# A change to a kernel

A Trainium2 kernel in Tile for eight cores. Each change is traced through the code before it is run; then its result is given, and at the end why.

## The inputs

From the reference program:

~~~python
kernel_name = 'mk_hybrid_d1_jaxref_r8_e5d653'
~~~

The reference program's inputs, by name, type and shape, before any split over the cores:

~~~text
L0_attn_a_x: bfloat16 [4, 1024, 128]
L0_attn_a_qkv_w: bfloat16 [384, 128]
L0_attn_a_qkv_b: bfloat16 [384]
L0_attn_a_out_w: bfloat16 [128, 128]
L0_attn_a_out_b: bfloat16 [128]
L0_attn_b_Wq_down: bfloat16 [128, 1024]
L0_attn_b_Wk_down: bfloat16 [128, 1024]
L0_attn_b_Wv_down: bfloat16 [128, 1024]
L0_attn_b_Wq_up_c: bfloat16 [64, 4]
L0_attn_b_Wq_up_e: bfloat16 [64, 4]
L0_attn_b_Wk_up_c: bfloat16 [64, 4]
L0_attn_b_Wk_up_e: bfloat16 [64, 4]
L0_attn_b_Wv_up: bfloat16 [64, 8]
L0_attn_b_Wc: bfloat16 [128, 128]
L0_ffn_W_exp: bfloat16 [128, 512]
L0_ffn_b_exp: bfloat16 [512]
L0_ffn_up_weights: bfloat16 [9, 256, 2, 2]
L0_ffn_up_bias: bfloat16 [512]
L0_ffn_down_weights: bfloat16 [9, 256, 2, 2]
L0_ffn_W_con: bfloat16 [512, 128]
L0_ffn_b_con: bfloat16 [128]
L0_ffn_down_bias: bfloat16 [128]
~~~

## The kernel

This version passes the check below. Parts that the changes do not touch are left out, as marked.

~~~python
import math
import ml_dtypes
import numpy as np
from concourse import bass, mybir
from concourse.libnrt import (
    TRN2_NUM_CORES_PER_NODE,
    PhysicalAddress,
    get_dma_mask_from_physical,
    logical_to_physical_core_id,
)
from concourse.kernels.custom_comms.operand import DstId, remote_transfer
F32 = mybir.dt.float32
BF = mybir.dt.bfloat16
ALU = mybir.AluOpType
ACTF = mybir.ActivationFunctionType
NODE = TRN2_NUM_CORES_PER_NODE
BF_NP = ml_dtypes.bfloat16
NBS = (3, 2)
CHUNKS = [[0, 1], [2], [3]]
OFFSET = 60.0
ALL8 = ("core_a", "core_b", "hbm")
def input_shard_spec():
    return {
        "L0_attn_b_Wq_down": (None, ALL8),
        "L0_attn_b_Wk_down": (None, ALL8),
        "L0_attn_b_Wv_down": (None, ALL8),
        "L0_ffn_W_exp": (ALL8, None),
        "L0_ffn_W_con": (None, ALL8),
    }
def _bf(a):
    return np.ascontiguousarray(np.asarray(a, dtype=np.float32).astype(BF_NP))
def _consts():
    c = {}
    ident = np.eye(128)
# ... lines 35 to 101 left out
def _phys(logical, node):
    return logical_to_physical_core_id(logical, node, trn_type="TRN2")
# ... lines 104 to 108 left out
    pa = PhysicalAddress.from_phys(pd)
# ... lines 110 to 121 left out
def kernel(tc, ins, outs):
    nc = tc.nc
    C = _consts()
    dram = {k: nc.inline_tensor(v, name="c_" + k) for k, v in C.items()}
    G8 = [list(range(8))]
    v, sc, pe, gp = nc.vector, nc.scalar, nc.tensor, nc.gpsimd
# ... lines 128 to 130 left out
    with es:
# ... lines 132 to 138 left out
        def ct(name, shape, dt=BF):
            return cp.tile(shape, dt, name=name)
        def misc(dt=F32):
            return psM.tile([128, 512 if dt == F32 else 1024], dt, name="misc", tag="misc")
        def big(i):
            return psS[i].tile([128, NBS[i], 512], F32, name="S%d" % i, tag="S")
# ... lines 145 to 147 left out
        X = ct("X", [128, 2, 4, 128])
        xv = x[:, :, :].rearrange("b (T a c r) d -> b c a r T d", T=4, a=2, c=2, r=64)
        sel = ct("sel", [128, 1152])
        qkvw = ct("qkvw", [128, 3, 128])
        nc.sync.dma_start(out=qkvw[:], in_=ins["L0_attn_a_qkv_w"][:, :].rearrange("(i p) d -> p i d", p=128))
        sc.dma_start(out=sel[:, 0:640], in_=dram["sel"][:, 0:640])
        for s_, eng, pid in ((0, nc.sync, pid_s), (1, sc, pid_a)):
            cidx = pid % 2 if s_ == 0 else 1 - pid % 2
            for a in range(2):
                src = xv[bass.ds(pid // 2, 1), bass.ds(cidx, 1), a].rearrange("o u r T d -> (o u r) T d")
                eng.dma_start(out=X[64 * a : 64 * a + 64, s_], in_=src)
        pc = pid_s % 2
        ident = sel[:, 0:128]
        selsg = lambda g: sel[:, 128 + 128 * g : 256 + 128 * g]
        selg = lambda g: sel[:, 640 + 128 * g : 768 + 128 * g]
        brow = ct("brow", [1, 384])
        sc.dma_start(out=brow[:], in_=ins["L0_attn_a_qkv_b"][:].unsqueeze(0))
        cols = ct("cols", [128, 8], F32)
        sc.dma_start(out=cols[:], in_=dram["cols"][:, :])
        tab = ct("tab", [128, 1536])
        nc.sync.dma_start(out=tab[:], in_=dram["tab"][:, :].rearrange("(c p) f -> c p f", c=2)[bass.ds(pc, 1)].rearrange("o p f -> (o p) f"))
        dtab = ct("dtab", [128, 17, 64])
        nc.sync.dma_start(
            out=dtab[:],
            in_=dram["dtab"][:, :].rearrange("(c p) (h q) -> c p h q", c=2, h=17)[bass.ds(pc, 1)].rearrange("o p h q -> (o p) h q"),
        )
        bw = ct("bw", [64, 2, 7, 4, 4])
        bw2 = ct("bw2", [128, 2, 2, 2, 4])
        for i, n in enumerate(("L0_ffn_up_weights", "L0_ffn_down_weights")):
            w = ins[n][:, :, :, :]
            nc.sync.dma_start(out=bw[:, i], in_=w[0:7].rearrange("s (c m) i j -> m s c (i j)", m=64))
            nc.sync.dma_start(out=bw2[:, i], in_=w[7:9].rearrange("s (c m) i j -> m s c (i j)", m=128))
        bsel = ct("bsel", [64, 7, 2, 128])
        nc.sync.dma_start(out=bsel[:], in_=dram["bsel"][:, :].rearrange("p (s b q) -> p s b q", s=7, b=2))
        wdn = ct("wdn", [128, 3, 128])
        for i, n in enumerate("qkv"):
            nc.sync.dma_start(out=wdn[:, i, :], in_=ins["L0_attn_b_W%s_down" % n][:, :])
        wexp = ct("wexp", [17, 512])
        nc.sync.dma_start(out=wexp[0:16, :], in_=ins["L0_ffn_W_exp"][:, :])
        nc.sync.dma_start(out=wexp[16:17, :], in_=ins["L0_ffn_b_exp"][:].unsqueeze(0))
        wcon = ct("wcon", [128, 4, 16])
        nc.sync.dma_start(out=wcon[:], in_=ins["L0_ffn_W_con"][:, :].rearrange("(c p) d -> p c d", p=128))
        ups = ct("ups", [128, 24])
        for half in range(2):
            for i, (n, w) in enumerate((("Wq_up_c", 4), ("Wq_up_e", 4), ("Wk_up_c", 4), ("Wk_up_e", 4), ("Wv_up", 8))):
                nc.sync.dma_start(out=ups[64 * half : 64 * half + 64, 4 * i : 4 * i + w], in_=ins["L0_attn_b_" + n][:, :])
        upr = ct("upr", [4, 128])
        nc.sync.dma_start(out=upr[:], in_=ins["L0_ffn_up_bias"][:].rearrange("(c p) -> c p", p=128))
        outw = ct("outw", [128, 128])
        nc.sync.dma_start(out=outw[:], in_=ins["L0_attn_a_out_w"][:, :])
        rows = ct("rows", [1, 3, 128])
        for i, n in enumerate(("L0_attn_a_out_b", "L0_ffn_b_con", "L0_ffn_down_bias")):
            nc.sync.dma_start(out=rows[:, i, :], in_=ins[n][:].unsqueeze(0))
        nc.sync.dma_start(out=sel[:, 640:1152], in_=dram["sel"][:, 640:1152])
        wc = ct("wc", [128, 128])
        nc.sync.dma_start(out=wc[:], in_=ins["L0_attn_b_Wc"][:, :])
        trig = ct("trig", [128, 2, 1024], F32)
        tsrc = dram["trig"][:, :].rearrange("(c p) f -> c p f", c=2)
        for h in range(16):
            nc.sync.dma_start(out=trig[8 * h : 8 * h + 8], in_=tsrc[bass.ds(pc, 1)].rearrange("o p (k t) -> (o p) k t", k=2))
        nhalf = ct("nhalf", [128, 8], F32)
        gp.memset(nhalf[:], -0.5)
        ones = ct("ones", [1, 128])
        gp.memset(ones[:], 1.0)
        warm = ct("warm", [128, 1], F32)
        v.memset(warm[:], 0.0)
        sc.activation(warm[:], warm[:], ACTF.Exp)
        WE = ct("WE", [128, 2, 16, 32])
        v.memset(WE[:], 0.0)
        brc = ct("brc", [1, 640])
        gp.memset(brc[:], 0.0)
        vA = ct("vA", [128, 8, 16, 9])
        vB = ct("vB", [128, 8, 16, 9])
        gp.memset(vA[:, :, :, 8:9], 1.0)
        cut = 128 * CHUNKS[-1][0]
        fins = [ct("fin0", [128, 8, cut]), ct("fin1", [128, 8, 528 - cut])]
        good = ct("good", [128, 2, 16], F32)
        gp.memset(good[:], 1.0)
        def ln_stats(src, n, tag):
            st = wk.tile([128, n, 6], F32, name="st" + tag)
            mv = wk.tile([128, n, 2], F32, name="mv" + tag)
            ve = wk.tile([128, n], F32, name="ve" + tag)
            rs = wk.tile([128, n], F32, name="rs" + tag)
            for i in range(n):
                v.bn_stats(st[:, i, :], src[i])
            for i in range(n):
                v.bn_aggr(mv[:, i, :], st[:, i, :])
            v.tensor_scalar(ve[:], mv[:, :, 1], 1e-5, None, ALU.add)
            gp.tensor_tensor(rs[:], ve[:], nhalf[:, 0:n], op=ALU.pow)
            return mv, rs
        def gen_layernorm(src, n, dst, tag):
            mv, rs = ln_stats([src[:, i, :] for i in range(n)], n, tag)
            yield
            for i in range(n):
                v.tensor_scalar(dst[:, i, :], src[:, i, :], mv[:, i, 0:1], rs[:, i : i + 1], ALU.subtract, ALU.mult)
        def to_feature_major(src, n, dst):
            ps = misc(BF)
            for i in range(n):
                pe.transpose(ps[:, i * 128 : (i + 1) * 128], src[:, i, :], ident)
            v.tensor_copy(dst, ps[:, 0 : n * 128])
        order = es.enter_context(ExitStack())
# ... lines 249 to 258 left out
        ps = misc(BF)
        for i in range(3):
            pe.transpose(ps[:, i * 128 : (i + 1) * 128], qkvw[:, i, :], ident)
        psv = ps[:, 0:384].rearrange("p (h t d) -> p t h d", h=16, t=3)
        r8 = 1.0 / math.sqrt(8.0)
        for t in range(3):
            v.tensor_scalar(wT[:, t, :].rearrange("p (h d) -> p h d", h=16), psv[:, t], r8 if t == 1 else 1.0, None, ALU.mult)
        for t in range(2):
            gp.tensor_copy(WE[:, t, :, 0:8], wT[:, t, :].rearrange("p (h d) -> p h d", h=16))
        Z = ct("Z", [128, 2, 2, 256])
        qc = ct("qc", [128, 512])
        prod = ct("prod", [128, 512])
        def norm_half(hf, mv, rs):
            xn = wk.tile([128, 2, 2, 128], BF, name="xn")
            nm = wk.tile([128, 2], F32, name="nm")
            v.scalar_tensor_tensor(nm[:], mv[:, 2:4, 0], -1.0, rs[:, 2:4], op0=ALU.mult, op1=ALU.mult)
            for i in range(2):
                v.tensor_scalar(xn[:, 0, i], X[:, 0, 2 * hf + i], mv[:, i, 0:1], rs[:, i : i + 1], ALU.subtract, ALU.mult)
                sc.activation(xn[:, 1, i], X[:, 1, 2 * hf + i], ACTF.Identity, bias=nm[:, i : i + 1], scale=rs[:, 2 + i : 3 + i])
            ps = misc(BF)
            for i in range(4):
                pe.transpose(ps[:, i * 128 : (i + 1) * 128], xn[:, i // 2, i % 2], ident)
            v.tensor_copy(Z[:, hf].rearrange("p s t -> p (s t)"), ps[:, 0:512])
        def stats_half(hf):
            return ln_stats([X[:, s_, 2 * hf + i] for s_ in range(2) for i in range(2)], 4, "x")
        def products(hf):
            c0 = 256 * hf
            ps, ps2 = misc(), misc()
            pe.matmul(ps[:, 0:256], wT[:, 0, :], Z[:, hf, 0], start=True, stop=True)
            pe.matmul(ps2[:, 0:256], wT[:, 1, :], Z[:, hf, 0], start=True, stop=True)
            v.tensor_scalar(qc[:, c0 : c0 + 256], ps[:, 0:256], bcol[:, 4:5], None, ALU.add)
            v.tensor_tensor(prod[:, c0 : c0 + 256], ps2[:, 0:256], qc[:, c0 : c0 + 256], op=ALU.mult)
        def prep_q(g, hf):
            ps = misc()[:, 0:256]
            c0, c1 = 256 * hf, 256 * hf + 256
            pe.matmul(ps, WE[:, 0, 4 * g : 4 * g + 4, :].rearrange("p h e -> p (h e)"), Z[:, hf, 0], start=True, stop=False)
            pe.matmul(ps, selsg(g), prod[:, c0:c1], start=False, stop=True)
            v.scalar_tensor_tensor(qlo[g][:, c0:c1], ps, bcol[:, g : g + 1], tab[:, c0:c1], op0=ALU.add, op1=ALU.add)
            v.tensor_scalar(qno[g][:, c0:c1], qlo[g][:, c0:c1], cols[:, 1:2], None, ALU.mult)
            v.tensor_scalar(qup[g][:, c0:c1], qlo[g][:, c0:c1], cols[:, 0:1], None, ALU.mult)
        def prep_k(g, half, h0, h1):
            n = 256 * (h1 - h0)
            ps = misc()[:, 0:n]
            for hf in range(h0, h1):
                o = 256 * (hf - h0)
                pe.matmul(
                    ps[:, o : o + 256], WE[:, 1, 4 * g : 4 * g + 4, :].rearrange("p h e -> p (h e)"), Z[:, hf, half], start=True, stop=True, skip_group_check=True
                )
            o = 512 + 512 * half + 256 * h0
            v.scalar_tensor_tensor(
                kA[g][:, 4 * h0 : 4 * h1, half, :],
                tab[:, o : o + n].rearrange("p (k r) -> p k r", r=64),
                cols[:, 4 + g : 5 + g],
                ps.rearrange("p (k r) -> p k r", r=64),
                op0=ALU.mult,
                op1=ALU.add,
            )
        def value_mm(ps, o, wv, zo_, zt_):
            pe.matmul(ps[0:64, o : o + 128], zo_, wv, start=True, stop=True, skip_group_check=True)
            pe.matmul(ps[64:128, o : o + 128], zt_, wv, start=True, stop=True, skip_group_check=True)
        def prep_v(hf):
            ps = misc()
            for kb in range(4):
                value_mm(ps, kb * 128, wT[:, 2, :], Z[:, hf, 0, 64 * kb : 64 * kb + 64], Z[:, hf, 1, 64 * kb : 64 * kb + 64])
            v.tensor_copy(vA[:, 4 * hf : 4 * hf + 4, :, 0:8], ps[:].rearrange("p (k h d) -> p k h d", h=16, d=8))
        def gen_prep(g):
            for half in range(2):
                prep_k(g, half, 0, 2)
                yield
            prep_q(g, 0)
            yield
        def gen_prep2():
            for g in range(4):
                prep_q(g, 1)
                yield
        mv0 = stats_half(0)
        bsrc = brow[:].rearrange("o (h t d) -> o t h d", h=16, t=3)
        bvr = ct("bvr", [1, 128])
        gp.tensor_copy(brc[:, 0:512].rearrange("o (h e) -> o h e", h=16)[:, :, 0:8], bsrc[:, 0])
        gp.tensor_copy(brc[:, 512:640].rearrange("o (h d) -> o h d", h=16), bsrc[:, 0])
        gp.tensor_copy(bvr[:].rearrange("o (h d) -> o h d", h=16), bsrc[:, 2])
        bcol = ct("bcol", [128, 6], F32)
        norm_half(0, *mv0)
        ps = misc()
        for t in range(6):
            lt = brc[:, 128 * t : 128 * t + 128] if t < 5 else bvr[:]
            pe.matmul(ps[:, t : t + 1], lt, ones[:, 0:1], start=True, stop=True, skip_group_check=True)
        v.tensor_copy(bcol[:], ps[:, 0:6])
        products(0)
        prep_k(0, 0, 0, 1)
        prep_k(0, 1, 0, 1)
        prep_q(0, 0)
        mv1 = stats_half(1)
        def rest_of_start():
            prep_v(0)
            norm_half(1, *mv1)
            prep_k(0, 0, 1, 2)
            prep_k(0, 1, 1, 2)
            prep_v(1)
            products(1)
        class Part:
            pass
        seq = []
        def make_parts(ci, causal):
            qts = CHUNKS[ci]
            total = sum(min(128, 128 * qt + 128 - 64 * kb) for qt in qts for kb in range(2 * qt + 2)) if causal else 4096
            limit = min(512, -(-total // (-(-total // 512)) // 64) * 64)
            banks, cur, used = [], [], 0
            for kb in range(8):
                for qt in qts:
                    lo, hi = 128 * qt, 128 * qt + 128
                    if causal:
                        lo = max(lo, 64 * kb)
                        if lo >= hi:
                            continue
                    if used + hi - lo > limit:
                        banks.append((cur, used))
                        cur, used = [], 0
                    cur.append((kb, lo, hi, used))
                    used += hi - lo
            banks.append((cur, used))
            info = []
            for slots, w in banks:
                runs, diags = [], []
                for kb, lo, hi, o in slots:
                    for t in range(lo // 64, hi // 64):
                        src = 3 if causal else (1 if t < kb else 2 if t == kb else 0)
                        oo = o + 64 * t - lo
                        r = runs[-1] if runs else None
# ... lines 388 to 414 left out
        def emit_qk(p):
            p.S = big(p.si)
            nr = max(len(e[2][2]) for e in p.ent)
            for ri in range(nr):
                for bi, (h, b, (slots, w, runs, diags)) in enumerate(p.ent):
                    if ri >= len(runs):
                        continue
                    kb, src, lo, hi, o = runs[ri]
                    g, r0 = h // 4, 32 * (h % 4)
                    qop = (qlo, qup, qno, qB)[src][g]
                    kop = (kB if p.causal else kA)[g]
                    pe.matmul(
                        p.S[:, bi, o : o + hi - lo],
                        kop[r0 : r0 + 32, kb].rearrange("p a r -> p (a r)"),
                        qop[r0 : r0 + 32, lo:hi],
                        start=(ri == 0),
                        stop=(ri == len(runs) - 1),
                        skip_group_check=True,
                    )
        def emit_exp(p):
            n = len(p.ent)
            p.P = pp.tile([128, NBS[0], 512], BF, name="P", tag="P")
            i = 0
            while i < n:
                j = i + 1
                w = p.ent[i][2][1]
                while j < n and p.ent[j][2][1] == w:
                    j += 1
                sc.activation(p.P[:, i:j, 0:w], p.S[:, i:j, 0:w], ACTF.Exp)
                i = j
            i = 0
            while i < n:
                j = i + 1
                while j < n and p.ent[j][1] == p.ent[i][1] and p.ent[j][0] == p.ent[j - 1][0] + 1:
                    j += 1
                h0 = p.ent[i][0]
                for o in p.ent[i][2][3]:
                    pd = p.P[:, i:j, o : o + 64]
                    if p.causal:
                        v.tensor_tensor(pd, pd, dtab[:, 16:17, :].to_broadcast([128, j - i, 64]), op=ALU.min)
                    else:
                        v.tensor_tensor(pd, pd, dtab[:, h0 : h0 + j - i, :], op=ALU.mult)
                i = j
# ... lines 458 to 475 left out
        def new_acc():
            acc = psA.tile([128, 512], F32, name="acc", tag="acc")
            v.memset(acc[:], 0.0)
            return acc
        def normalise(n, acc):
            av = acc[:, 0 : n * 144].rearrange("p (t h e) -> p t h e", t=n, h=16)
            rec = wk.tile([128, n, 16], F32, name="rec")
            v.reciprocal(rec[:], av[:, :, :, 8])
            for lim, op in ((1e30, ALU.is_le), (1e-30, ALU.is_ge)):
                v.scalar_tensor_tensor(good[:, 0:n], av[:, :, :, 8], lim, good[:, 0:n], op0=op, op1=ALU.mult)
            ao = wk.tile([128, n, 16, 8], BF, name="ao")
            for i in range(n):
                v.tensor_tensor(ao[:, i], av[:, i, :, 0:8], rec[:, i, :].unsqueeze(2).to_broadcast([128, 16, 8]), op=ALU.mult)
            return ao
        def gen_project(n, ao, wo, base_x, out_x):
            aT = wk.tile([128, n * 128], BF, name="aT")
            to_feature_major(ao[:].rearrange("p t h d -> p t (h d)"), n, aT[:])
            yield
            ps = misc()
            for i in range(n):
                pe.matmul(ps[:, i * 128 : (i + 1) * 128], aT[:, i * 128 : (i + 1) * 128], wo, start=True, stop=True, skip_group_check=True)
            v.tensor_tensor(out_x, ps[:, 0 : n * 128].rearrange("p (t d) -> p t d", t=n), base_x, op=ALU.add)
# ... lines 498 to 500 left out
        ab = ct("ab", [128, 128], F32)
        def gen_bias():
            ps = misc(BF)
            pe.transpose(ps[:, 0:128], outw[:], ident)
            v.tensor_copy(woT[:], ps[:, 0:128])
            bvb = ct("bvb", [128, 128])
            v.tensor_copy(bvb[:], bcol[:, 5:6].to_broadcast([128, 128]))
            yield
            ps = misc()
            pe.matmul(ps[:, 0:128], ones[:], rows[:, 1, :], start=True, stop=False, skip_group_check=True)
            pe.matmul(ps[:, 0:128], ones[:], rows[:, 2, :], start=False, stop=True, skip_group_check=True)
            v.tensor_copy(fb[:], ps[:, 0:128])
            yield
            ps = misc()
            pe.matmul(ps[:, 0:128], bvb[:], woT[:], start=True, stop=False, skip_group_check=True)
            pe.matmul(ps[:, 0:128], ones[:], rows[:, 0, :], start=False, stop=True, skip_group_check=True)
            v.tensor_copy(ab[:], ps[:, 0:128])
            gp.tensor_tensor(xb[:], X[:, 0], ab[:].unsqueeze(1).to_broadcast([128, 4, 128]), op=ALU.add)
            yield
        F = {}
        def gen_fold():
# ... lines 522 to 543 left out
            yu = wk.tile([128, 4, 17], F32, name="yu")
            v.tensor_copy(yu[:], ps[:, 0:128].rearrange("p (c f) -> p c f", c=4)[:, :, 0:17])
            yd = wk.tile([128, 4, 16], F32, name="yd")
# ... lines 547 to 578 left out
            for step in range(9):
                t1s = []
                for u in range(2):
                    s = step if u == 0 else 8 - step
                    t1 = wk.tile([128, 4, ws[u]], F32, name="t1%d" % u)
# ... lines 584 to 586 left out
                for u in range(2):
                    s = step if u == 0 else 8 - step
                    if s < 7:
                        st = 2**s
                        yp = wk.tile([128, 4, ws[u]], F32, name="yp%d" % u)
# ... lines 592 to 599 left out
                    elif s == 7:
                        yps.append([(ys[u][:, 1 - c :: 2, :], slice(c, 4, 2)) for c in range(2)])
                    else:
                        yps.append([(ys[u][:, 2 - 2 * c : 4 - 2 * c, :], slice(2 * c, 2 * c + 2)) for c in range(2)])
                yield
                t2s = []
                for u in range(2):
                    s = step if u == 0 else 8 - step
                    t2 = wk.tile([128, 4, ws[u]], F32, name="t2%d" % u)
                    for src, cs in yps[u]:
                        b_ = dco[:, u, s, cs, 1].unsqueeze(2).to_broadcast([128, src.shape[1], ws[u]])
                        v.tensor_tensor(t2[:, cs, :], src, b_, op=ALU.mult)
                    t2s.append(t2)
                for u in range(2):
                    yn = wk.tile([128, 4, ws[u]], F32, name="yn%d" % u)
                    gp.tensor_tensor(yn[:], t1s[u][:], t2s[u][:], op=ALU.add)
                    ys[u] = yn
                yield
            yu, yd = ys
            v.tensor_copy(mine[:, 80:144].rearrange("p (c f) -> p c f", c=4), yu[:, :, 0:16])
            v.tensor_copy(mine[:, 144:208].rearrange("p (c f) -> p c f", c=4), yd[:])
            beff = ct("beff", [128, 4], F32)
            ps = misc(BF)
            pe.transpose(ps[:, 0:4], upr[:], ident[0:4, 0:4])
            v.tensor_tensor(beff[:], yu[:, :, 16], ps[:, 0:4], op=ALU.add)
            allw = ct("allw", [128, 8, 208])
            with tc.collective(replica_groups=G8, shared_outs=[allw[:]], sems=1, stream="w") as cc:
                inc = cc.remote_dma_broadcast_einops(allw[:], mine[:], remote_sem=cc.sems[0], repeat="R p f -> S p R f")
                cc.wait_inc(cc.sems[0], inc, acquire=[allw[:]])
            wB = ct("wB", [128, 5, 128])
            for i in range(5):
                gp.tensor_copy(wB[:, i, :].rearrange("p (r f) -> p r f", r=8), allw[:, :, 16 * i : 16 * i + 16])
            wup = ct("wup", [128, 512])
            wupT = ct("wupT", [128, 4, 128])
            wdnE = ct("wdnE", [128, 4, 128])
            for cidx in range(4):
                gp.tensor_copy(wupT[:, cidx, :].rearrange("p (r f) -> p r f", r=8), allw[:, :, 80 + 16 * cidx : 96 + 16 * cidx])
                gp.tensor_copy(wdnE[:, cidx, :].rearrange("p (r f) -> p r f", r=8), allw[:, :, 144 + 16 * cidx : 160 + 16 * cidx])
            F.update(wB=wB, wdnE=wdnE, beff=beff, wup=wup)
            for _ in range(4):
                yield
            ps = misc(BF)
            for cidx in range(4):
                pe.transpose(ps[:, cidx * 128 : cidx * 128 + 128], wupT[:, cidx, :], ident)
            v.tensor_copy(wup[:], ps[:, 0:512])
            yield
        def gen_ffn(xin, n, out):
            xfb = wk.tile([128, n, 128], F32, name="xfb")
            gp.tensor_tensor(xfb[:], xin, fb[:].unsqueeze(1).to_broadcast([128, n, 128]), op=ALU.add)
            xn = wk.tile([128, n, 128], BF, name="fxn")
            yield from gen_layernorm(xin, n, xn, "f")
            yield
            zf = wk.tile([128, n * 128], BF, name="fz")
            to_feature_major(xn, n, zf[:])
            yield
            hp = w1.tile([128, 4, n * 128], F32, name="hp")
            hT = wk.tile([128, 4, n * 128], BF, name="hT")
            nc_ = 512 // (128 * n)
            nc_ = 1 if nc_ == 1 else 4 // n
            for c in range(0, 4, nc_):
                ps = misc()
                for i in range(nc_):
                    o = i * n * 128
                    pe.matmul(
                        ps[:, o : o + n * 128], F["wup"][:, (c + i) * 128 : (c + i) * 128 + 128], zf[:], start=True, stop=True, skip_group_check=True
                    )
                v.tensor_tensor(
                    hp[:, c : c + nc_, :],
                    ps[:, 0 : nc_ * n * 128].rearrange("p (c t) -> p c t", c=nc_),
                    F["beff"][:, c : c + nc_].unsqueeze(2).to_broadcast([128, nc_, n * 128]),
                    op=ALU.add,
                )
                yield
            sc.activation(hT[:], hp[:], ACTF.Gelu)
            yield
            ps = misc()
            for i in range(n):
                for cidx in range(4):
                    pe.matmul(
                        ps[:, i * 128 : i * 128 + 128],
                        hT[:, cidx, i * 128 : i * 128 + 128],
                        F["wdnE"][:, cidx, :],
                        start=(cidx == 0),
                        stop=(cidx == 3),
                        skip_group_check=True,
                    )
            v.tensor_tensor(out, ps[:, 0 : n * 128].rearrange("p (t d) -> p t d", t=n), xfb[:], op=ALU.add)
        nC = len(CHUNKS)
        zBo = ct("zBo", [128, 512])
        zBt = [ct("zBt%d" % i, [128, 128 * len(q)]) for i, q in enumerate(CHUNKS)]
        x1 = ct("x1", [128, 4, 128], F32)
        x2 = ct("x2", [128, 4, 128], F32)
        x3 = ct("x3", [128, 4, 128], F32)
        xout = ct("xout", [128, 528])
        def rope(z, wi, tc_, ts_, o):
            n = o.shape[-1]
            ps = misc()
            pa, pr = ps[:, 0:256], ps[:, 256:512]
            pe.matmul(pa[:, :n], F["wB"][:, wi, :], z, start=True, stop=True, skip_group_check=True)
            pe.matmul(pr[:, :n], F["wB"][:, wi + 1, :], z, start=True, stop=True, skip_group_check=True)
            t1 = wk.tile([128, 256], F32, name="rt1")
            t2 = wk.tile([128, 256], F32, name="rt2")
            sh = lambda ap: ap[:, :n] if len(tc_.shape) == 2 else ap[:, :n].rearrange("p (i c r) -> p i c r", c=2, r=64)
            v.tensor_tensor(sh(t1), sh(pa), tc_, op=ALU.mult)
            v.tensor_tensor(sh(t2), sh(pr), ts_, op=ALU.mult)
            v.tensor_tensor(o, t1[:, :n], t2[:, :n], op=ALU.add)
        def gen_middle(ci, ao):
            qts = CHUNKS[ci]
            n = len(qts)
            a, b = qts[0], qts[-1] + 1
            c0, c1 = 128 * a, 128 * b
            w = c1 - c0
            need("bias")
            yield from gen_project(n, ao, woT[:], xb[:, a:b, :], x1[:, a:b, :])
            need("fold")
            yield from gen_ffn(x1[:, a:b, :], n, x2[:, a:b, :])
            xn = wk.tile([128, n, 128], BF, name="fxn")
            yield from gen_layernorm(x2[:, a:b, :], n, xn, "f")
            yield
            to_feature_major(xn, n, zBo[:, c0:c1])
            other = zBt[ci]
            with tc.collective(replica_groups=G8, shared_outs=[other[:]], sems=1, stream="z%d" % ci) as cc:
                for arm in tc.SwitchCoreId([mybir.EngineType.Pool], n=2 * NODE):
                    ne = _send(tc, cc, arm, (arm.logical % 8) ^ 1, zBo[:, c0:c1], other[:])
                cc.wait_inc(cc.sems[0], ne, acquire=[other[:]])
            yield
            qcb, kob, ktb = (wk.tile([128, 256], BF, name=nm_)[:, 0:w] for nm_ in ("qcb", "kob", "ktb"))
            rope(zBo[:, c0:c1], 0, trig[:, 0, c0:c1], trig[:, 1, c0:c1], qcb)
            yield
            rope(zBo[:, c0:c1], 2, trig[:, 0, c0:c1], trig[:, 1, c0:c1], kob)
            prb = wk.tile([128, 256], BF, name="prb")
# ... lines 731 to 733 left out
            def exp_k(src, half):
                for g in range(0, 4, ng):
                    ps = misc()
                    for i in range(ng):
                        pe.matmul(ps[:, i * w : i * w + w], selg(g + i), src, start=True, stop=True, skip_group_check=True)
                    v.tensor_scalar(
                        kBall[:, g : g + ng, c0 // 64 : c1 // 64, half, :],
                        ps[:].rearrange("p (g k r) -> p g k r", g=ng, r=64),
                        cols[:, 2:3],
                        None,
                        ALU.add,
                    )
                    yield
            yield from exp_k(kob, 0)
            for g in range(0, 4, ng):
                ps = misc()
                for i in range(ng):
                    pe.matmul(ps[:, i * w : i * w + w], selg(g + i), qcb, start=True, stop=False, skip_group_check=True)
                    pe.matmul(ps[:, i * w : i * w + w], selsg(g + i), prb[:, :w], start=False, stop=True, skip_group_check=True)
                v.tensor_scalar(qBall[:, g : g + ng, c0:c1], ps[:].rearrange("p (g q) -> p g q", g=ng), cols[:, 3:4], None, ALU.add)
                yield
            rope(other[:], 2, trig[:, 0, 512 + c0 : 512 + c1], trig[:, 1, 512 + c0 : 512 + c1], ktb)
            yield
            for k0 in range(2 * a, 2 * b, 4):
                k1 = min(k0 + 4, 2 * b)
                ps = misc()
                for kb in range(k0, k1):
                    value_mm(ps, (kb - k0) * 128, F["wB"][:, 4, :], zBo[:, 64 * kb : 64 * kb + 64], other[:, 64 * kb - c0 : 64 * kb - c0 + 64])
                v.tensor_copy(vB[:, k0:k1, :, 0:8], ps[:, 0 : 128 * (k1 - k0)].rearrange("p (k h d) -> p k h d", h=16, d=8))
                yield
            yield from exp_k(ktb, 1)
        def gen_last_project(ci, ao):
            qts = CHUNKS[ci]
            n = len(qts)
            a, b = qts[0], qts[-1] + 1
            yield from gen_project(n, ao, wc[:], x2[:, a:b, :], x3[:, a:b, :])
        def gen_last(ci, a, b):
# ... lines 771 to 775 left out
            yield from gen_ffn(x3[:, a:b, :], n, xout[:, 128 * a : 128 * b].rearrange("p (t d) -> p t d", d=128))
            fin = fins[ci == nC - 1]
            with tc.collective(replica_groups=G8, shared_outs=[fin[:]], sems=1, stream="f%d" % ci) as cc:
                for arm in tc.SwitchCoreId([mybir.EngineType.Pool], n=2 * NODE):
                    r = arm.logical % 8
                    _send(tc, cc, arm, 0, xout[:, e0:e1], fin[:, r])
                    if r == 0:
                        lg = arm.logical % NODE
                        node = arm.node_id_4 & 1
                        total = 0
                        for s in range(8):
                            total += bin(get_dma_mask_from_physical(_phys(lg + s, node), _phys(lg, node))).count("1")
                        cc.wait_inc(cc.sems[0], total, acquire=[fin[:]])
            ov = outs[0][:, :, :].rearrange("b (T a c r) d -> c a T r b d", T=4, a=2, c=2, r=64)
            fv = fin[:, :, 0 : n * 128].rearrange("p (b c) (T d) -> p c T b d", c=2, d=128)
            lastc = ci == nC - 1
            for c_ in range(2):
                for a_ in range(2):
                    for T in range(a, b):
                        eng = sc if lastc and a_ else nc.sync
                        eng.dma_start(out=ov[c_, a_, T], in_=fv[64 * a_ : 64 * a_ + 64, c_, T - a])
        lanes = (deque(), deque())
        done = set()
        def step(lane):
            while lanes[lane]:
                name, gen = lanes[lane][0]
                try:
                    next(gen)
                    return True
                except StopIteration:
                    done.add(name)
                    lanes[lane].popleft()
            return False
        def need(name):
            while name not in done:
                (lane,) = [i for i in range(2) if any(q == name for q, _ in lanes[i])]
                step(lane)
        parts = []
        for causal in (False, True):
            for ci in range(nC):
                ps_ = make_parts(ci, causal)
                for p in ps_:
                    if causal:
                        p.need.append("mid%d" % ci)
                    else:
                        for h, _, _ in p.ent:
                            if h >= 4:
                                p.need.append("prep%d" % (h // 4))
                        if ci:
                            p.need.append("prep_q2")
                parts += ps_
        for g in range(1, 4):
            lanes[0].append(("prep%d" % g, gen_prep(g)))
        lanes[0].append(("prep_q2", gen_prep2()))
        lanes[1].append(("fold", gen_fold()))
        lanes[1].append(("bias", gen_bias()))
        emitted = 0
        def ahead(i):
            nonlocal emitted
            while emitted < len(parts) and emitted <= i:
                for nm_ in parts[emitted].need:
                    need(nm_)
                emit_qk(parts[emitted])
                emitted += 1
        ahead(1)
        rest_of_start()
        pending = []
        def flush():
            while pending:
                p = pending.pop(0)
                emit_pv(p, p.acc)
                if p.last:
                    ao = normalise(len(CHUNKS[p.ci]), p.acc)
                    if p.causal:
                        lanes[1].append(("proj%d" % p.ci, gen_last_project(p.ci, ao)))
                        if p.ci == nC - 2:
                            lanes[1].append(("last%d" % p.ci, gen_last(p.ci, 0, CHUNKS[p.ci][-1] + 1)))
                        elif p.ci == nC - 1:
                            lanes[1].append(("last%d" % p.ci, gen_last(p.ci, CHUNKS[p.ci][0], 4)))
                    else:
                        lane = 0 if len(lanes[0]) <= len(lanes[1]) else 1
                        lanes[lane].append(("mid%d" % p.ci, gen_middle(p.ci, ao)))
        for t, p in enumerate(parts):
            if any(q.startswith("mid") and q not in done for q in p.need):
                flush()
            ahead(t)
            if p.first:
                flush()
                acc = new_acc()
            p.acc = acc
            emit_exp(p)
            nxt = t + 2
            if nxt < len(parts) and all(q in done or not q.startswith("mid") for q in parts[nxt].need):
                ahead(nxt)
            flush()
            pending.append(p)
            if t == 12:
                for fin in fins:
                    gp.memset(fin[:], 1.0)
                gp.memset(vB[:, :, :, 8:9], 1.0)
            step(0)
            step(1)
        flush()
        while step(0) or step(1):
            pass
        order.close()
        bad = ct("bad", [1, 1], mybir.dt.int32)
        okp = ct("okp", [128, 1])
        onec = ct("onec", [128, 1])
        gp.memset(onec[:], 1.0)
        v.tensor_reduce(okp[:], fins[1][:, :, 512 - cut : 528 - cut], axis=mybir.AxisListType.XY, op=ALU.min)
        ps = misc()
        pe.matmul(ps[0:1, 0:1], okp[:], onec[:], start=True, stop=True)
        v.tensor_scalar(bad[:], ps[0:1, 0:1], 127.5, None, ALU.is_lt)
        flag = nc.values_load(bad[0:1, 0:1], min_val=0, max_val=1)
        def run(gen):
            for _ in gen:
                pass
        def safe_attention(qC, kC, V, causal, O):
            with tc.For_i(0, 16) as h:
                pick = wk.tile([128, 8], BF, name="pick")
                v.tensor_copy(pick[:], ident[:, bass.ds(h * 8, 8)])
                sl = wk.tile([128, 1], F32, name="slope")
                v.tensor_copy(sl[:], slopes[:, bass.ds(h, 1)])
                Vh = wk.tile([128, 8, 8], BF, name="Vh")
                v.tensor_copy(Vh[:], V[:, :, bass.ds(h * 8, 8)])
                for src, dst in ((qC, qh), (kC, kh)):
                    for c in range(2):
                        ps = misc()
                        pe.matmul(ps[0:8, :], pick[:], src[:, 512 * c : 512 * c + 512], start=True, stop=True)
                        v.tensor_copy(dst[:, 512 * c : 512 * c + 512], ps[0:8, :])
                Oh = wk.tile([128, 8, 8], BF, name="Oh")
                for i in range(8):
                    S = big(i % 2)
                    for c in range(2):
                        pe.matmul(S[:, c, :], qh[:, 128 * i : 128 * i + 128], kh[:, 512 * c : 512 * c + 512], start=True, stop=True)
                    Sv = S[:, 0:2, :].rearrange("p c k -> p (c k)")
                    o = 896 - 128 * i
                    sb = w1.tile([128, 1024], F32, name="sb")
                    if causal:
                        v.tensor_tensor(sb[:], Sv, later[:, o : o + 1024], op=ALU.add)
                    else:
                        v.scalar_tensor_tensor(sb[:], far[:, o : o + 1024], sl[:], Sv, op0=ALU.mult, op1=ALU.add)
                    mx = wk.tile([128, 1], F32, name="mx")
                    v.tensor_reduce(mx[:], sb[:], axis=mybir.AxisListType.X, op=ALU.max)
                    v.tensor_scalar(mx[:], mx[:], -1.0, None, ALU.mult)
                    P = w1.tile([128, 1024], BF, name="Ps")
                    den = wk.tile([128, 1], F32, name="den")
                    sc.activation(P[:], sb[:], ACTF.Exp, bias=mx[:], accum_out=den[:])
                    ps = misc(BF)
                    for kb in range(8):
                        pe.transpose(ps[:, 128 * kb : 128 * kb + 128], P[:, 128 * kb : 128 * kb + 128], ident)
                    PT = w1.tile([128, 8, 128], BF, name="PT")
                    v.tensor_copy(PT[:].rearrange("p k q -> p (k q)"), ps[:])
                    po = misc()
                    for kb in range(8):
                        pe.matmul(po[:, 0:8], PT[:, kb, :], Vh[:, kb, :], start=(kb == 0), stop=(kb == 7))
                    v.reciprocal(den[:], den[:])
                    v.tensor_scalar(Oh[:, i, :], po[:, 0:8], den[:], None, ALU.mult)
                v.tensor_copy(O[:, :, bass.ds(h * 8, 8)], Oh[:])
        def safe_z(src, zT):
            for i in range(0, 8, 2):
                xn = wk.tile([128, 2, 128], BF, name="sxn")
                run(gen_layernorm(src[:, i : i + 2, :], 2, xn, "f"))
                to_feature_major(xn, 2, zT[:, 128 * i : 128 * i + 256])
        def safe_values(zT, wv, V):
            for i in range(8):
                ps = misc()
                pe.matmul(ps[:, 0:128], zT[:, 128 * i : 128 * i + 128], wv, start=True, stop=True)
                v.tensor_copy(V[:, i, :], ps[:, 0:128])
        def safe_out(O, wo, src, dst, bias):
            for i in range(0, 8, 2):
                run(gen_project(2, O[:, i : i + 2, :].rearrange("p t (h d) -> p t h d", d=8), wo, src[:, i : i + 2, :], dst[:, i : i + 2, :]))
                if bias is not None:
                    v.tensor_tensor(dst[:, i : i + 2, :], dst[:, i : i + 2, :], bias[:].unsqueeze(1).to_broadcast([128, 2, 128]), op=ALU.add)
        with tc.If(flag != 0):
# ... lines 952 to 960 left out
            xs = ct("xs", [128, 8, 128])
            zT = ct("zT", [128, 1024])
            qC = ct("qC", [128, 1024])
            kC = ct("kC", [128, 1024])
            V = ct("V", [128, 8, 128])
            O = ct("O", [128, 8, 128])
            y = [ct("y%d" % i, [128, 8, 128], F32) for i in range(2)]
            yo = ct("yo", [128, 8, 128])
            with tc.For_i(0, 4) as b:
                nc.sync.dma_start(out=xs[:], in_=x[:, :, :].rearrange("b (i p) d -> b p i d", p=128)[bass.ds(b, 1)].rearrange("o p i d -> (o p) i d"))
                safe_z(xs, zT)
                for c in range(2):
                    cs = slice(512 * c, 512 * c + 512)
                    ps = misc()
                    pe.matmul(ps[:], wT[:, 0, :], zT[:, cs], start=True, stop=True)
                    v.tensor_scalar(qC[:, cs], ps[:], bcol[:, 4:5], None, ALU.add)
                    ps = misc()
                    pe.matmul(ps[:], wT[:, 1, :], zT[:, cs], start=True, stop=True)
                    v.tensor_copy(kC[:, cs], ps[:])
                safe_values(zT, wT[:, 2, :], V)
                safe_attention(qC, kC, V, False, O)
                safe_out(O, woT[:], xs, y[0], ab)
                for i in range(0, 8, 2):
                    run(gen_ffn(y[0][:, i : i + 2, :], 2, y[1][:, i : i + 2, :]))
                safe_z(y[1], zT)
                tv = trig[:].rearrange("p k (c i r) -> p k i c r", c=2, r=64)
                for i in range(0, 8, 2):
                    cs = slice(128 * i, 128 * i + 256)
                    rope(zT[:, cs], 0, tv[:, 0, i : i + 2], tv[:, 1, i : i + 2], qC[:, cs])
                    rope(zT[:, cs], 2, tv[:, 0, i : i + 2], tv[:, 1, i : i + 2], kC[:, cs])
                safe_values(zT, F["wB"][:, 4, :], V)
                safe_attention(qC, kC, V, True, O)
                safe_out(O, wc[:], y[1], y[0], None)
                for i in range(0, 8, 2):
                    run(gen_ffn(y[0][:, i : i + 2, :], 2, yo[:, i : i + 2, :]))
                nc.sync.dma_start(
                    out=outs[0][:, :, :].rearrange("b (i p) d -> b p i d", p=128)[bass.ds(b, 1)].rearrange("o p i d -> (o p) i d"), in_=yo[:]
                )
~~~

## The check

Each version is built for the chip and then run in the instruction-level simulator with its race detector on. The run must end, and the outputs must be finite and agree with the reference within bounds. A version can fail by a data race, a semaphore race, a deadlock, NaN or inf, wrong values, a read of memory that it has not written, or a refusal by the build. The simulator fills memory that was never written with NaN and refuses most reads of bytes that still belong to an earlier tile. Tile gives a tile its slot at its first write; tiles of one tag take their slots in the order in which the code first writes them, while other ready work may be reordered; a deadlock over slots is found when the kernel is built.

## Change 1, to the kernel above

~~~diff
--- before.py
+++ after.py
@@ -179,6 +179,8 @@
             nc.sync.dma_start(out=bw2[:, i], in_=w[7:9].rearrange("s (c m) i j -> m s c (i j)", m=128))
         bsel = ct("bsel", [64, 7, 2, 128])
         nc.sync.dma_start(out=bsel[:], in_=dram["bsel"][:, :].rearrange("p (s b q) -> p s b q", s=7, b=2))
+        outw = ct("outw", [128, 128])
+        rows = ct("rows", [1, 3, 128])
         wdn = ct("wdn", [128, 3, 128])
         for i, n in enumerate("qkv"):
             nc.sync.dma_start(out=wdn[:, i, :], in_=ins["L0_attn_b_W%s_down" % n][:, :])
@@ -191,13 +193,11 @@
         for half in range(2):
             for i, (n, w) in enumerate((("Wq_up_c", 4), ("Wq_up_e", 4), ("Wk_up_c", 4), ("Wk_up_e", 4), ("Wv_up", 8))):
                 nc.sync.dma_start(out=ups[64 * half : 64 * half + 64, 4 * i : 4 * i + w], in_=ins["L0_attn_b_" + n][:, :])
+        nc.sync.dma_start(out=outw[:], in_=ins["L0_attn_a_out_w"][:, :])
+        for i, n in enumerate(("L0_attn_a_out_b", "L0_ffn_b_con", "L0_ffn_down_bias")):
+            nc.sync.dma_start(out=rows[:, i, :], in_=ins[n][:].unsqueeze(0))
         upr = ct("upr", [4, 128])
         nc.sync.dma_start(out=upr[:], in_=ins["L0_ffn_up_bias"][:].rearrange("(c p) -> c p", p=128))
-        outw = ct("outw", [128, 128])
-        nc.sync.dma_start(out=outw[:], in_=ins["L0_attn_a_out_w"][:, :])
-        rows = ct("rows", [1, 3, 128])
-        for i, n in enumerate(("L0_attn_a_out_b", "L0_ffn_b_con", "L0_ffn_down_bias")):
-            nc.sync.dma_start(out=rows[:, i, :], in_=ins[n][:].unsqueeze(0))
         nc.sync.dma_start(out=sel[:, 640:1152], in_=dram["sel"][:, 640:1152])
         wc = ct("wc", [128, 128])
         nc.sync.dma_start(out=wc[:], in_=ins["L0_attn_b_Wc"][:, :])
@@ -269,12 +269,16 @@
         qc = ct("qc", [128, 512])
         prod = ct("prod", [128, 512])
         def norm_half(hf, mv, rs):
+            norm_half_b(hf, norm_half_a(hf, mv, rs))
+        def norm_half_a(hf, mv, rs):
             xn = wk.tile([128, 2, 2, 128], BF, name="xn")
             nm = wk.tile([128, 2], F32, name="nm")
             v.scalar_tensor_tensor(nm[:], mv[:, 2:4, 0], -1.0, rs[:, 2:4], op0=ALU.mult, op1=ALU.mult)
             for i in range(2):
                 v.tensor_scalar(xn[:, 0, i], X[:, 0, 2 * hf + i], mv[:, i, 0:1], rs[:, i : i + 1], ALU.subtract, ALU.mult)
                 sc.activation(xn[:, 1, i], X[:, 1, 2 * hf + i], ACTF.Identity, bias=nm[:, i : i + 1], scale=rs[:, 2 + i : 3 + i])
+            return xn
+        def norm_half_b(hf, xn):
             ps = misc(BF)
             for i in range(4):
                 pe.transpose(ps[:, i * 128 : (i + 1) * 128], xn[:, i // 2, i % 2], ident)
@@ -328,17 +332,24 @@
             prep_q(g, 0)
             yield
         def gen_prep2():
+            products(1)
+            yield
             for g in range(4):
                 prep_q(g, 1)
                 yield
         mv0 = stats_half(0)
+        mv1 = stats_half(1)
         bsrc = brow[:].rearrange("o (h t d) -> o t h d", h=16, t=3)
         bvr = ct("bvr", [1, 128])
         gp.tensor_copy(brc[:, 0:512].rearrange("o (h e) -> o h e", h=16)[:, :, 0:8], bsrc[:, 0])
         gp.tensor_copy(brc[:, 512:640].rearrange("o (h d) -> o h d", h=16), bsrc[:, 0])
         gp.tensor_copy(bvr[:].rearrange("o (h d) -> o h d", h=16), bsrc[:, 2])
+        for fin in fins:
+            gp.memset(fin[:], 1.0)
+        gp.memset(vB[:, :, :, 8:9], 1.0)
         bcol = ct("bcol", [128, 6], F32)
         norm_half(0, *mv0)
+        xn1 = norm_half_a(1, *mv1)
         ps = misc()
         for t in range(6):
             lt = brc[:, 128 * t : 128 * t + 128] if t < 5 else bvr[:]
@@ -348,14 +359,15 @@
         prep_k(0, 0, 0, 1)
         prep_k(0, 1, 0, 1)
         prep_q(0, 0)
-        mv1 = stats_half(1)
-        def rest_of_start():
+        norm_half_b(1, xn1)
+        def gen_start():
             prep_v(0)
-            norm_half(1, *mv1)
+            yield
             prep_k(0, 0, 1, 2)
             prep_k(0, 1, 1, 2)
+            yield
             prep_v(1)
-            products(1)
+            yield
         class Part:
             pass
         seq = []
@@ -626,21 +638,16 @@
             with tc.collective(replica_groups=G8, shared_outs=[allw[:]], sems=1, stream="w") as cc:
                 inc = cc.remote_dma_broadcast_einops(allw[:], mine[:], remote_sem=cc.sems[0], repeat="R p f -> S p R f")
                 cc.wait_inc(cc.sems[0], inc, acquire=[allw[:]])
-            wB = ct("wB", [128, 5, 128])
-            for i in range(5):
-                gp.tensor_copy(wB[:, i, :].rearrange("p (r f) -> p r f", r=8), allw[:, :, 16 * i : 16 * i + 16])
             wup = ct("wup", [128, 512])
-            wupT = ct("wupT", [128, 4, 128])
-            wdnE = ct("wdnE", [128, 4, 128])
-            for cidx in range(4):
-                gp.tensor_copy(wupT[:, cidx, :].rearrange("p (r f) -> p r f", r=8), allw[:, :, 80 + 16 * cidx : 96 + 16 * cidx])
-                gp.tensor_copy(wdnE[:, cidx, :].rearrange("p (r f) -> p r f", r=8), allw[:, :, 144 + 16 * cidx : 160 + 16 * cidx])
+            part = lambda o: allw[:, :, o : o + 16]
+            wB = [part(16 * i) for i in range(5)]
+            wdnE = [part(144 + 16 * i) for i in range(4)]
             F.update(wB=wB, wdnE=wdnE, beff=beff, wup=wup)
-            for _ in range(4):
+            for _ in range(3):
                 yield
             ps = misc(BF)
             for cidx in range(4):
-                pe.transpose(ps[:, cidx * 128 : cidx * 128 + 128], wupT[:, cidx, :], ident)
+                pe.transpose(ps[:, cidx * 128 : cidx * 128 + 128], part(80 + 16 * cidx), ident)
             v.tensor_copy(wup[:], ps[:, 0:512])
             yield
         def gen_ffn(xin, n, out):
@@ -678,7 +685,7 @@
                     pe.matmul(
                         ps[:, i * 128 : i * 128 + 128],
                         hT[:, cidx, i * 128 : i * 128 + 128],
-                        F["wdnE"][:, cidx, :],
+                        F["wdnE"][cidx],
                         start=(cidx == 0),
                         stop=(cidx == 3),
                         skip_group_check=True,
@@ -695,8 +702,8 @@
             n = o.shape[-1]
             ps = misc()
             pa, pr = ps[:, 0:256], ps[:, 256:512]
-            pe.matmul(pa[:, :n], F["wB"][:, wi, :], z, start=True, stop=True, skip_group_check=True)
-            pe.matmul(pr[:, :n], F["wB"][:, wi + 1, :], z, start=True, stop=True, skip_group_check=True)
+            pe.matmul(pa[:, :n], F["wB"][wi], z, start=True, stop=True, skip_group_check=True)
+            pe.matmul(pr[:, :n], F["wB"][wi + 1], z, start=True, stop=True, skip_group_check=True)
             t1 = wk.tile([128, 256], F32, name="rt1")
             t2 = wk.tile([128, 256], F32, name="rt2")
             sh = lambda ap: ap[:, :n] if len(tc_.shape) == 2 else ap[:, :n].rearrange("p (i c r) -> p i c r", c=2, r=64)
@@ -758,7 +765,7 @@
                 k1 = min(k0 + 4, 2 * b)
                 ps = misc()
                 for kb in range(k0, k1):
-                    value_mm(ps, (kb - k0) * 128, F["wB"][:, 4, :], zBo[:, 64 * kb : 64 * kb + 64], other[:, 64 * kb - c0 : 64 * kb - c0 + 64])
+                    value_mm(ps, (kb - k0) * 128, F["wB"][4], zBo[:, 64 * kb : 64 * kb + 64], other[:, 64 * kb - c0 : 64 * kb - c0 + 64])
                 v.tensor_copy(vB[:, k0:k1, :, 0:8], ps[:, 0 : 128 * (k1 - k0)].rearrange("p (k h d) -> p k h d", h=16, d=8))
                 yield
             yield from exp_k(ktb, 1)
@@ -818,17 +825,21 @@
                     if causal:
                         p.need.append("mid%d" % ci)
                     else:
+                        if any(sl[0] >= 4 for e in p.ent for sl in e[2][0]):
+                            p.need.append("start")
                         for h, _, _ in p.ent:
                             if h >= 4:
                                 p.need.append("prep%d" % (h // 4))
                         if ci:
                             p.need.append("prep_q2")
                 parts += ps_
+        lanes[0].append(("start", gen_start()))
         for g in range(1, 4):
             lanes[0].append(("prep%d" % g, gen_prep(g)))
+            if g == 2:
+                lanes[0].append(("bias", gen_bias()))
         lanes[0].append(("prep_q2", gen_prep2()))
         lanes[1].append(("fold", gen_fold()))
-        lanes[1].append(("bias", gen_bias()))
         emitted = 0
         def ahead(i):
             nonlocal emitted
@@ -838,7 +849,6 @@
                 emit_qk(parts[emitted])
                 emitted += 1
         ahead(1)
-        rest_of_start()
         pending = []
         def flush():
             while pending:
@@ -864,17 +874,16 @@
                 acc = new_acc()
             p.acc = acc
             emit_exp(p)
+            if t < 2:
+                step(0)
             nxt = t + 2
             if nxt < len(parts) and all(q in done or not q.startswith("mid") for q in parts[nxt].need):
                 ahead(nxt)
             flush()
             pending.append(p)
-            if t == 12:
-                for fin in fins:
-                    gp.memset(fin[:], 1.0)
-                gp.memset(vB[:, :, :, 8:9], 1.0)
             step(0)
-            step(1)
+            if t >= 2:
+                step(1)
         flush()
         while step(0) or step(1):
             pass
@@ -988,7 +997,7 @@
                     cs = slice(128 * i, 128 * i + 256)
                     rope(zT[:, cs], 0, tv[:, 0, i : i + 2], tv[:, 1, i : i + 2], qC[:, cs])
                     rope(zT[:, cs], 2, tv[:, 0, i : i + 2], tv[:, 1, i : i + 2], kC[:, cs])
-                safe_values(zT, F["wB"][:, 4, :], V)
+                safe_values(zT, F["wB"][4], V)
                 safe_attention(qC, kC, V, True, O)
                 safe_out(O, wc[:], y[1], y[0], None)
                 for i in range(0, 8, 2):
~~~

### Trace

1. Hunks in order.
 - `outw`, `rows`: tiles and loads move earlier on the SP queue.
 - `norm_half` splits into `_a` (wk tiles `xn`, `nm`) and `_b` (misc bank, `Z`).
 - `gen_prep2` gains `products(1)`.
 - `mv1` is computed before `norm_half(0)`. The memsets of `fins` and of `vB[..., 8:9]` move to the start. `xn1` is made early, and `norm_half_b(1, xn1)` follows `prep_q(0, 0)`.
 - `rest_of_start` becomes the generator `gen_start`.
 - `wB`, `wdnE` and the input of the `wup` transpose become strided slices of `allw`; the gather copies go, and four yields become three.
 - `gen_ffn`, `rope`, `value_mm` and `safe_values` index lists.
 - Parts gain the need `"start"`. Lane 0 holds start, prep1, prep2, bias, prep3, prep_q2; lane 1 holds fold.
 - The main loop adds `step(0)` for t < 2 and runs `step(1)` only from t = 2.

2. Moved loads. Do `outw` and `rows` have a reader before their write? The readers are in `gen_bias`, which only runs from a lane. Both writes are traced in the prologue, on tiles with their own names. Closed.

3. Statistics. `ln_stats(..., "x")` now runs twice before `norm_half(0)` reads `mv0` and `rs0`. The wk buffer count is left out. With two slots both sets stand together. With one, the second `mvx` must wait for the readers of the first, `nm` and two `tensor_scalar` among them. None of those needs anything of `mv1`, and they write `xn` and `nm`, other tags. With two slots no cycle closes. The X tokens 2 and 3 come from the same DMAs as before.

4. `xn`. First trip: `norm_half_a(0)` writes `xn`, and `norm_half_b(0)` reads it at once with four transposes. Second trip: `xn1` is written, then read after `prep_q(0, 0)`. Between them misc, `bcol`, `qc`, `prod`, `kA[0]`, `qlo[0]`, `qno[0]` and `qup[0]` are written, with no other `xn`. With one slot, `xn1` waits for the first four transposes, which are already traced. `sc` and `v` write disjoint halves of the tile, as intended. Closed.

5. Who writes `Z[:, 1]` before its reads? The readers are `prep_k(0, half, 1, 2)` and `prep_v(1)` in `gen_start`, `prep_k(g, half, 0, 2)` in `gen_prep`, and `products(1)` and `prep_q(g, 1)` in `gen_prep2`. `norm_half_b(1, xn1)` is traced before any lane steps and before `ahead(1)`, so all see it.

6. `products(1)` fills columns 256 to 511 of `qc` and `prod`. Who reads those? Of `prod`, only `prep_q(g, 1)`, which follows it in the same generator; of `qc`, only `products(1)` itself. Chunk 0 holds query tiles 0 and 1, columns 0 to 255, from `prep_q(g, 0)`. Chunks 1 and 2 carry `"prep_q2"` when `ci` is nonzero. `products` takes two misc tiles; `ps` and `ps2` are released by the two DVE operations that follow, the same pair as `products(0)`. Closed.

7. `kA` of group 0. Slots for chunk 0: total 4096 gives limit 512; each kb takes 2 × 128 columns, so banks hold kb (0,1), (2,3), (4,5), (6,7). Can a part read kb 4 to 7 before `prep_k(0, half, 1, 2)`? The new test is `sl[0] >= 4` over `e[2][0]`; `emit_qk` unpacks `e[2]` as `(slots, w, runs, diags)`, and a slot is `(kb, lo, hi, used)`, so the test reads kb. `ahead` calls `need("start")` before `emit_qk`. The assembly of parts is partly left out, but this test follows the slots whatever the packing. Parts with h ≥ 4 need prep1 to prep3, behind start in lane 0. Closed.

8. `vA` before `emit_pv`. t = 0: `emit_exp`, then the added `step(0)` runs at least `prep_v(0)` (or `ahead(1)` already finished start). `flush()` finds `pending` empty; part 0 is appended; `step(0)` runs the two `prep_k`. t = 1: `emit_exp`, `step(0)` runs `prep_v(1)`, then `flush()` emits PV of part 0. So kb 0 to 3 precede the first PV, and any part with kb ≥ 4 had the whole of start run in `ahead`. The ones column comes from the old prologue memset. The body of `emit_pv` is left out; the access to `vA` is inferred from its role. By the first flush with a pending part all eight blocks are written in any case, since three steps have run. Closed strongly.

9. Lanes. Can `need` re-enter a running generator or miss a name? `gen_middle` calls `need("bias")`. In lane 0 a mid sits behind bias, so bias is done. In lane 1 it steps lane 0, whose entries up to bias call no `need` in the printed lines. `need("fold")` from a lane 0 mid steps lane 1, where fold is the head until done. `(lane,)` finds one lane, since bias is in one deque only. The left-out part of `gen_fold` formerly ran ahead of bias in one lane, so needing bias there would already have re-entered itself. A middle trip: `need("prep3")` drains what is left of prep1, prep2, bias and prep3, if anything. Last: the closing `while step(0) or step(1)` drains both lanes.

10. `xb`, `woT`, `fb`. They are read in `gen_project` and `gen_ffn` after `need("bias")`. `gen_bias` reads `bcol`, `rows`, `outw` and `X`, all of the prologue. Closed.

11. Early memsets. Could a memset of `fins` overwrite a peer's send? The sends lie in `gen_last`, long after; `shared_outs=[fin[:]]` names the tile whose earlier memset access Tile tracks. Earlier memsets only widen the distance. The column `vB[..., 8:9]` is disjoint from the later `vB[:, k0:k1, :, 0:8]`. The flag read of `fins[1]` still sees ones or sent data.

12. Strided operands. `part(o)` is [128, 8, 16] with steps 208 and 1 inside a partition of 1664 elements. Largest offset: 144 + 48 = 192, end 208, in bounds. Dim 0 carries all 128 partitions, and later dims stay within the row, as the Trainium skill requires in the SBUF page on partitions from dim 0. Column order r·16 + f equals the removed copies' `(r f)`, so stationary columns, moving columns and the transposed rows keep their meaning.

13. Are such patterns legal for TensorE? `F["wB"][wi]` is stationary with 128 columns; `F["wdnE"][cidx]` and `F["wB"][4]` are moving with 128 columns against outputs of 128; `part(80 + 16 * cidx)` is transposed into 128 columns. The SBUF page describes an operand as one start address plus step/count pairs up to 4-D, and reports matmul operands with a later step on both sides, so hardware allows it. Byte offsets are even, suiting bf16. Whether the builder compares [128, 8, 16] with a flat 128 by shape or by count is not printed; no printed line refuses it. This remains a residual risk.

14. Ordering of the new `allw` readers. Formerly Pool copied after `cc.wait_inc(..., acquire=[allw[:]])`; now PE reads directly. The acquire names all of `allw`, so a PE read is a tracked dependency on it. The waits that went with the removed copies protected `wB`, `wupT` and `wdnE`, which no longer exist; no other line writes `allw`. `F` is filled before `done` gains fold. `wup` is written by DVE after the transposes, before fold ends.

15. Remaining uses. `safe_values(zT, F["wB"][4], V)` has a moving operand of 128 columns, as in step 13. The only replaced indexings of `wB` and `wdnE` in the printed lines are all converted. Space falls: 1280 + 1024 + 1024 bytes per partition go.

16. Weighing. No fault follows from the printed lines. The riskiest new access is the three-dimensional `part` slice fed straight to TensorE; its bounds and column order close by `part = lambda o: allw[:, :, o : o + 16]`, and its ordering by `acquire=[allw[:]]`. The early parts close by `p.need.append("start")`. If the version failed, a build refusal on the operand's shape would come first. The forecast is that it passes.

Verdict before the run: it passes the check (chance of passing: 80 in 100).

### Result

The version was refused by the build.

~~~text
AssertionError: matmul: the stationary operand (lhsT) lowers to [[1664, 128], [208, 8], [1, 16]], which must be a [K, M] pattern with exactly one free dimension (got 3 dims including the partition dim); slice or rearrange lhsT so its free dims merge (the compiler back end: "RHS AP can only have one free dimension")
~~~

## Trying a fix

The build refuses a stationary operand `[[1664, 128], [208, 8], [1, 16]]`. `allw` has rows of 8 × 208 = 1664 elements, so `part` gives 8 blocks of 16 columns, 208 apart. As 208 is not 16, the free dimensions cannot merge. The change's `part` slices reach stationary use twice: `F["wB"][wi]` and `F["wB"][wi + 1]` in `rope` (indices 0 to 3), and `part(80 + 16 * cidx)` in the transpose. There the data is likely `lhsT`: `upr`, [4, 128], transposes onto 128 partitions. `gen_fold` is traced first, so the transpose likely raised the message. These operands need dense 128-column copies in (r f) order. `F["wdnE"][cidx]` and `F["wB"][4]` are moving operands, outside this rule, and can stay direct.

~~~diff
--- before.py
+++ after.py
@@ -641,5 +641,10 @@
             wup = ct("wup", [128, 512])
             part = lambda o: allw[:, :, o : o + 16]
-            wB = [part(16 * i) for i in range(5)]
+            wBs = ct("wBs", [128, 4, 128])
+            wupT = ct("wupT", [128, 4, 128])
+            for i in range(4):
+                gp.tensor_copy(wBs[:, i, :].rearrange("p (r f) -> p r f", r=8), part(16 * i))
+                gp.tensor_copy(wupT[:, i, :].rearrange("p (r f) -> p r f", r=8), part(80 + 16 * i))
+            wB = [wBs[:, i, :] for i in range(4)] + [part(64)]
             wdnE = [part(144 + 16 * i) for i in range(4)]
             F.update(wB=wB, wdnE=wdnE, beff=beff, wup=wup)
@@ -648,5 +653,5 @@
             ps = misc(BF)
             for cidx in range(4):
-                pe.transpose(ps[:, cidx * 128 : cidx * 128 + 128], part(80 + 16 * cidx), ident)
+                pe.transpose(ps[:, cidx * 128 : cidx * 128 + 128], wupT[:, cidx, :], ident)
             v.tensor_copy(wup[:], ps[:, 0:512])
             yield
~~~

Each stationary slice now has one free dimension of 128 at step 1, in the former column order. The two tiles take 2048 bytes per partition, less than the 3328 that the change freed. Pool waits for the acquired `allw`, and TensorE for the copies. The remaining risk is the moving [128, 8, 16] pattern against a flat 128-column output, or a fault elsewhere in the reordered start that the build refusal hid. A pass is likelier. Chance of passing: 77 in 100.

The patched version passed the check.

The run confirms that the build accepts the version once both stationary uses read dense copies and the moving `part` slices stay direct; it was not run on a chip. The patch cures the fault. It gives up direct reads for `wB` indices 0 to 3 and for the `wup` transpose. No run tested the two copies apart, and which use raised the message stays open. By the message's rule the `part` slices cannot stay direct in `rope`, since `F["wB"][wi]` stands in the lhsT place; for the transpose this rests on the data being lhsT there.

## Why change 1 failed

The deciding rule comes from the message, not from a limit of bounds or ordering: in this build the lhsT of a matmul without `perf_mode=DoubleRow` may keep only one free dimension after its dimensions are merged. The rule applies to the transpose if that is built as the matmul `in.T @ identity` that the Trainium skill's TensorE page describes, with the data in the stationary place. Before the change, the Pool copies into `wB` and `wupT` protected these lines, because every slice of those tiles was a dense run of 128 elements.

On a chip. The build refuses this version, so no program exists and nothing reaches a chip.

The trace in hindsight. Step 13 went wrong. It saw that `F["wB"][wi]` is stationary, then asked only whether the builder compares "[128, 8, 16] with a flat 128 by shape or by count", and answered "no printed line refuses it", leaving only a residual risk. That treated stationary and moving operands alike. Of `part(80 + 16 * cidx)` it noted only that it is transposed into 128 columns, and did not ask which operand place the data takes. It leaned on the SBUF page's report of matmul operands with a later step, which does not show that this builder lets a stationary operand keep two free dimensions.

The diff gave a clue: it removed exactly the copies that made every slice flat before TensorE read it. Steps 12 and 14 checked bounds, column order and waits, which hold but do not bear on operand form. Step 16 did name the slice as the riskiest access and a refusal as the first failure. The patched version passed with the moving slices still direct, so the mismatch that step 13 feared was not refused there.

To carry over. When a change feeds a strided slice straight to a matmul (without `perf_mode=DoubleRow`) in place of a gathered copy, check the stationary operand separately: its free dimensions must merge into one. In this case the moving operand was accepted with two.
